# A change to a kernel

A Trainium2 kernel in raw Bass. Each change is traced through the code before it is run; then its result is given, and at the end why.

## The inputs

The reference program's inputs, by name, type and shape:

~~~text
L0_attn_x: float32 [8, 512, 128]
L0_attn_w_qkv: float32 [384, 128]
L0_attn_w_proj: float32 [128, 128]
L0_attn_b_proj: float32 [128]
L0_ffn_gamma: float32 [128]
L0_ffn_beta: float32 [128]
L0_ffn_Wg: float32 [8, 128]
L0_ffn_W1: float32 [8, 128, 512]
L0_ffn_b1: float32 [8, 512]
L0_ffn_W2: float32 [8, 512, 128]
L0_ffn_b2: float32 [8, 128]
L0_c: float32 [8, 128]
L0_wmod: float32 [128, 768]
L1_attn_Wq: float32 [128, 128]
L1_attn_bq: float32 [128]
L1_attn_Wk: float32 [128, 128]
L1_attn_bk: float32 [128]
L1_attn_Wv: float32 [128, 1024]
L1_attn_bv: float32 [1024]
L1_attn_gamma: float32 [128]
L1_attn_beta: float32 [128]
L1_ffn_gate_w: float32 [8, 128]
L1_ffn_expert_w: float32 [8, 128, 128]
L1_c: float32 [8, 128]
L1_wmod: float32 [128, 768]
~~~

## The kernel

This version passes the check below. Parts that the changes do not touch are left out, as marked.

~~~python
import concourse.bass as bass
from concourse import mybir
from contextlib import ExitStack
f32 = mybir.dt.float32
bf16 = mybir.dt.bfloat16
i32 = mybir.dt.int32
ALU = mybir.AluOpType
ACT = mybir.ActivationFunctionType
AX = mybir.AxisListType
P = 128
B, S, D = 8, 512, 128
PAIRS = B // 2
NT = 2 * S // P
QL = S // NT
NC = S // P
EPS = 1e-5
E = 8
F = 512
FC = F // P
H0, DH0 = 16, 8
H1, DH1 = 8, 16
KX = DH0 * H0 + H0
KS = 6 * DH1
KM = KS + 12
HEADS, GROUPS = B * H1, 2 * B
TILES = 2 * NT + E - 1
TG = (TILES + 3) // 4
HR = 6
WR = 5
W2AT = F + FC
ROW = W2AT + FC * D
PR = 2
BUFB = 17920
def tiles_of(g):
    return range(4 * g, min(4 * g + 4, TILES))
def on_pool(i, j):
    return j % 2 == 0
POOL_TILES = [(i, j) for i in (2, 3) for j in range(NT) if on_pool(i, j)]
def halves(i):
    return 2 if i == PAIRS - 1 else 1
def group(n):
    b, k = divmod(n, 2)
    return (2 * PAIRS - 2 + k, b - (2 * PAIRS - 2)) if n >= 4 * (PAIRS - 1) else (b, k)
def same_rows(n):
    return n - 3 if n == 4 * (PAIRS - 1) + 1 else n - 4
ORDERS = {
# ... lines 47 to 147 left out
    "DVE": """
        an1.0.0 pc.0.0 an2.0.0 an1.1.0 ps.0.0 aph.0.0 apk.0.0 apk.0.1 akx.0.0 anm.0.0 anm.0.1 apr.0.0 an2.1.0 an1.2.0 bn1.0.0
        bn2.0.0 bn3.0.0 aph.1.0 bn4.0.0 apk.1.0 apk.1.1 akx.1.0 blm.0.0 anm.1.0 anm.1.1 blg.0.0 apr.1.0 an2.2.0 brk.0.0 bn1.1.0
        bgt.0.0 an1.3.0 aph.2.0 bgb.0.0 bn2.1.0 apk.2.0 apk.2.1 bn3.1.0 akx.2.0 anm.2.0 anm.2.1 bn4.1.0 apr.2.0 ps.1.0 an2.3.0
        bn1.2.0 blm.1.0 bn2.2.0 bn3.2.0 aph.3.0 blg.1.0 bgt.1.0 brk.1.0 apk.3.0 bgb.1.0 apk.3.1 akx.3.0 anm.3.0 anm.3.1 bn4.2.0
        apr.3.0 pvw.0.0 blm.2.0 ps.2.0 bn1.3.0 bn2.3.0 bn3.3.0 bcm.0.0 blg.2.0 bgt.2.0 bcm.0.1 brk.2.0 bcm.0.2 bcm.0.3 bcb.0.0
# ... lines 154 to 193 left out
PAIRED = {"pc", "pm", "pr", "atr", "aq", "akv", "akx", "anm", "aot", "apr", "btr", "blg", "brk", "bgb", "ctr", "cpq", "cpv", "s1",
          "mt", "fin", "fil", "dtr", "dlg", "rrk", "dx"}
def orders():
    order, use, unread, count = {}, {}, {}, {}
    for engine, text in ORDERS.items():
        order[engine] = []
        for word in text.split():
            word, own, us = word.partition("+") if "+" in word else word.partition("~")
            word, _, bank = word.partition("@")
            kind, i, j = word.split(".")
            it = kind, int(i), int(j)
            order[engine].append(it)
            if us:
                unread[it] = own == "+", int(us) / 10
            if bank:
                at = "pair" if kind in PAIRED else "one", int(bank)
                use[it] = at + (count.get(at, 0),)
                count[at] = count.get(at, 0) + 1
    return order, use, unread
class Own:
    def __init__(self, eng, sem):
        self.eng, self.sem, self.n = eng, sem, 0
    def count(self, ins):
        ins.then_inc(self.sem, 1)
        self.n += 1
    def wait(self, back=0):
        self.eng.wait_ge(self.sem, self.n - back)
    def link(self, ins):
        self.count(ins)
        self.wait()
def build(nc, io, out):
    ctx = ExitStack()
    with ctx:
        ctx.enter_context(nc.allow_non_contiguous_dma(reason="small weights, laid out by columns once"))
        def sb(name, shape, dt=f32):
            return ctx.enter_context(nc.sbuf_tensor(name, shape, dt))
        def sem(name):
            return ctx.enter_context(nc.semaphore(name))
        ORDER, USE, UNREAD = orders()
        OWN_NORMS = ("an1", "bn1", "bn3", "en1")
        NORMS = ("an1", "bn1", "bn3", "cn1", "cn3", "dn1", "en1")
        X = sb("X", [P, PAIRS * NT, D])
        modb = sb("modb", [P, 2, PAIRS, 4, D])
        identf = sb("identf", [P, P])
# ... lines 238 to 240 left out
        half = sb("half", [P, NT])
        epst = sb("epst", [P, NT])
        prio = sb("prio", [P, E])
        colm = sb("colm", [P, 2, 2, B])
# ... lines 245 to 250 left out
        dm2 = sb("dm2", [P, 1])
        dm3 = sb("dm3", [P, 1])
        st = sb("st", [P, len(NORMS), NT, 6])
        mom = sb("mom", [P, len(NORMS), NT, 2])
        rstd = sb("rstd", [P, len(NORMS), NT])
# ... lines 256 to 263 left out
        terms = sb("terms", [P, 2, 3, S], bf16)
        rest = sb("rest", [P, 2, S])
        modr = sb("modr", [P, 2, 2, D])
        vv = sb("vv", [P, 3, NC, H1, 32])
        mxs = sb("mxs", [P, 2, NC, 4])
        mxr = sb("mxr", [P, NC, 4])
        mxt = sb("mxt", [P, 2, NC, 12], bf16)
        PS = ctx.enter_context(nc.psum_tensor("PS", [P, 8, 512], f32))
        PSf = PS[:, :, :].rearrange("p b n -> p (b n)")
        def bank(b, n=1):
            return PSf[:, 512 * b:512 * (b + n)]
        class Area:
            def __init__(self, base, size):
                self.base, self.size, self.o = base, size, 0
            def take(self, *shape):
                n = 1
                for k in shape:
                    n *= k
                x = self.base[:, self.o:self.o + n]
                self.o += n
                assert self.o <= self.size, (self.o, self.size)
                if len(shape) == 1:
                    return x
                names = "abcdef"[:len(shape)]
                return x.rearrange("p (%s) -> p %s" % (" ".join(names), " ".join(names)), **dict(zip(names, shape)))
# ... lines 289 to 304 left out
        OT = ac.take(2, 8, 2, 64)
# ... lines 306 to 315 left out
        at = ab.o
# ... lines 317 to 322 left out
        sq, pm = ab.take(E, E), ab.take(NT, E)
# ... lines 324 to 331 left out
        before, thr = ab.take(E, E), ab.take(24)
# ... lines 333 to 351 left out
        stf = stk[:, :, :, :].rearrange("p k h n -> p (k h n)").bitcast(f32)
        cwide = stf[:, 0:1024].rearrange("p (l b q) -> p l b q", l=2, b=B)
        wmod = stf[:, 1024:1024 + 1536].rearrange("p (l n) -> p l n", l=2)
        wv_raw = stf[:, 3072:4096].rearrange("p (o j) -> p o j", j=8)
        bv_raw = stf[:, 4096:5120].rearrange("p (o j) -> p o j", j=8)
        cT, cs = (stf[:, 5120 + 16 * k:5136 + 16 * k].rearrange("p (l b) -> p l b", l=2) for k in range(2))
# ... lines 358 to 360 left out
        scr = terms[:, :, :, :].rearrange("p k t d -> p (k t d)").bitcast(f32)
        def dram(name, shape, dt=f32):
            return nc.dram_tensor(name, shape, dt, kind="Internal").ap()
        xs = [dram(f"slots_in{k}", [4 * TG * P, D]) for k in range(2)]
        yd = [dram(f"slots_out{k}", [4 * TG * P, D]) for k in range(2)]
        def slot_rows(buf, g, n):
            return buf[4 * P * g:4 * P * (g + 1)].rearrange("(p t) d -> p t d", p=P)[:, 0:n]
# ... lines 368 to 375 left out
        free = {"pair": [sem(f"banks{k}_free") for k in range(2)], "one": [sem(f"bank{k}_free") for k in range(3)]}
        s_silu, s_wx, s_mod, s_col, s_mod_c, s_pt, s_pv = (
            sem(n) for n in ("silu_exp", "c_wide", "mod_in_psum", "mod_cols", "mod_cols_in_psum", "mod_done", "v_weights"))
# ... lines 379 to 396 left out
        r_row, r_mod, r_oh, r_rank, r_et, r_pos, r_sc, r_xt, r_mm, r_sum, r_wd = (
            sem("r_" + n) for n in ("rows_in_psum", "modulated", "one_hot", "ranks", "tile_experts", "slots", "scattered", "slots_turned",
                                    "expert", "x", "weights_stored"))
# ... lines 400 to 404 left out
        def modrow(blk, pair, j):
            at = {(0, 2): 0, (0, 3): 1, (0, 4): 2, (0, 5): 3, (1, 0): 0, (1, 1): 1, (1, 2): 2, (1, 5): 3}[blk, j]
            return modb[:, blk, pair, at, :].unsqueeze(1).broadcast_to([P, NT, D])
        def tiles(buf, pair):
            return buf[:, pair * NT:pair * NT + NT, :]
        def over_experts(x):
            return x.unsqueeze(2).broadcast_to([P, NT, E])
        prio_b = prio[:, :].unsqueeze(1).broadcast_to([P, NT, E])
        def psum(kind, i=0, j=0):
            cls, n, _ = USE[kind, i, j]
            return bank(2 * n, 2) if cls == "pair" else bank(4 + n)
        def freed(kind, i=0, j=0):
            cls, n, _ = USE[kind, i, j]
            return free[cls][n]
        def granted(pe, kind, i=0, j=0):
            cls, n, k = USE[kind, i, j]
            if k:
                pe.wait_ge(free[cls][n], k)
        def emptied(eng, kind, i=0, j=0):
            cls, n, k = USE[kind, i, j]
            eng.wait_ge(free[cls][n], k + 1)
        def tokens4(ps, j):
            return ps[:, 512 * j:512 * j + 512].rearrange("p (t b q) -> p b t q", t=4, b=2)
        @block.sync
        def _(eng):
            def load_x(pair):
                eng.dma_start(tiles(X, pair), io["x"][pair]).then_inc(ldx[pair], 16)
# ... lines 432 to 446 left out
            def tile_weights(n):
                i, T = divmod(n, TILES)
                if T == 0:
                    eng.wait_ge(b_et, i + 1)
                if n >= WR:
                    eng.wait_ge(b_y, n - WR + 1)
                e = eng.value_load(et[i][0:1, T:T + 1], min_val=0, max_val=E - 1)
                eng.dma_start(ws[:, n % WR, :], io["experts"][bass.ds(e, 1)].rearrange("e p n -> p (e n)")).then_inc(w_in[n % WR], 16)
            for kind, i, j in ORDER["SP"]:
# ... lines 456 to 473 left out
                if kind == "ckp":
                    eng.wait_ge(b_cb, 1)
                    eng.wait_ge(s_pv, 1)
                    eng.wait_ge(s_pt, 3)
                    eng.wait_ge(s_kp, 1)
# ... lines 479 to 481 left out
                if kind == "cto":
                    eng.wait_ge(c_T, i + 1)
                    eng.wait_ge(c_t1, 2 * i + 2)
                    if i:
                        eng.wait_ge(s_in[(i - 1) % 2], 144 * ((i - 1) // 2 + 1))
                    eng.dma_start(split.rearrange("t j p n -> p t j n"), terms[:, :, :, :]).then_inc(t_out, 16)
                if kind == "cst":
                    eng.wait_ge(t_out, 16 * (i + 1))
                    if i >= 2:
                        eng.wait_ge(c_s2x, 32 * (i - 1))
                    def rows(t, j0, j1):
                        return split[t, j0:j1].rearrange("j (i h) n -> (j i) h n", h=H1)
# ... lines 494 to 535 left out
        def _(p):
# ... lines 537 to 565 left out
            for c0, cols in ((0, [[-DH0, H0], [0, DH0]]), (D, [[-DH0, H0]])):
                part = blockmask[:, c0:c0 + (D if c0 == 0 else H0)]
                own.wait()
                own.count(nc.gpsimd.affine_select(out=part, in_=part, compare_op=ALU.is_ge, fill=0.0, base=0,
                                                  pattern=cols, channel_multiplier=1))
                own.wait()
                own.count(nc.gpsimd.affine_select(out=part, in_=part, compare_op=ALU.is_ge, fill=0.0, base=DH0 - 1,
                                                  pattern=[[-s, n] for s, n in cols], channel_multiplier=-1))
            own.wait()
            nc.gpsimd.memset(dm3[:, :], 0.0).then_inc(consts, 1)
            tt = nc.gpsimd.tensor_tensor
            for kind, i, j in ORDER["POOL"]:
                if kind in NORMS:
                    n = NORMS.index(kind)
# ... lines 580 to 603 left out
                if kind == "anx":
                    p.wait_ge(s_pt, 1)
# ... lines 606 to 610 left out
                if kind == "bsc":
# ... lines 612 to 618 left out
                    for x in range(4 * j, 4 * j + 4):
                        k, t = divmod(x, NT)
                        nc.gpsimd.indirect_dma_start(
                            xs[i % 2], bass.IndirectOffsetOnAxis(ap=posi[i][:, k, t:t + 1], axis=0),
                            z2[:, t, :], None).then_inc(sc_out, 16)
                if kind == "bga":
                    if j == 0:
# ... lines 626 to 634 left out
                if kind == "cn2":
                    p.wait_ge(s_pt, 3)
# ... lines 637 to 639 left out
                if kind == "dmo":
                    if i == 0:
                        p.wait_ge(s_pt, 3)
                    p.wait_ge(d_z, i + 1)
                    z = zr[:, i]
                    own.link(tt(z, z, modr[:, i, 1, :].unsqueeze(1).broadcast_to([P, NT, D]), ALU.mult))
                    tt(z, z, modr[:, i, 0, :].unsqueeze(1).broadcast_to([P, NT, D]), ALU.add).then_inc(r_mod, 1)
                if kind == "rsc":
                    if j == 0:
                        p.wait_ge(r_pos, 1)
                        p.wait_ge(r_mod, 2)
                    for x in range(4 * j, 4 * j + 4):
                        k, t = divmod(x, NT)
                        nc.gpsimd.indirect_dma_start(
                            xs[0], bass.IndirectOffsetOnAxis(ap=posi[0][:, k, t:t + 1], axis=0), zr[:, k, t, :], None).then_inc(r_sc, 16)
                if kind == "rga":
                    if j == 0:
# ... lines 657 to 682 left out
        def _(a):
# ... lines 684 to 688 left out
            for kind, i, j in ORDER["ACT"]:
# ... lines 690 to 692 left out
                if kind == "pm":
                    a.wait_ge(s_mod, 2 * i + j + 1)
                    nc.scalar.copy(modb[:, i, 2 * j:2 * j + 2].rearrange("p r j d -> p r (j d)"),
                                   ps.rearrange("p (r n) -> p r n", r=2)).then_inc(freed(*it), 1)
                if kind == "atr":
                    if i == 0:
                        a.wait_ge(s_col, 1)
                    a.wait_ge(a_tr, i + 1)
                    if i:
                        a.wait_ge(a_pr, i)
                    for t in range(2):
                        for bb in range(2):
                            last = nc.scalar.activation(x4a[:, bb, 4 * t:4 * t + 4, :], tokens4(ps, t)[:, bb], ACT.Identity,
                                                        bias=colm[:, 0, 0, 2 * i + bb:2 * i + bb + 1],
                                                        scale=colm[:, 0, 1, 2 * i + bb:2 * i + bb + 1])
# ... lines 708 to 833 left out
                if kind == "dtr" and i >= 2:
# ... lines 835 to 837 left out
                    for t in range(2):
                        for bb in range(2):
                            last = nc.scalar.activation(x4[:, bb, 4 * t:4 * t + 4, :], tokens4(ps, t)[:, bb], ACT.Identity,
                                                        bias=colm[:, 1, 0, 2 * i + bb:2 * i + bb + 1],
                                                        scale=colm[:, 1, 1, 2 * i + bb:2 * i + bb + 1])
                    last.then_inc(freed(*it), 1)
                if kind == "dlt":
# ... lines 845 to 847 left out
                    for bb in range(2):
                        last = nc.scalar.activation(x4[:, bb, 4 * j:4 * j + 4, :], tokens4(ps, 0)[:, bb], ACT.Identity,
                                                    bias=colm[:, 1, 0, 2 * i + bb:2 * i + bb + 1],
                                                    scale=colm[:, 1, 1, 2 * i + bb:2 * i + bb + 1])
                    last.then_inc(freed(*it), 1)
        @block.vector
        def _(v):
            own = Own(v, own_v)
            tt = nc.vector.tensor_tensor
            v.wait_ge(s_silu, 1)
            own.link(nc.vector.tensor_scalar(cs[:, :, :], cs[:, :, :], 1.0, None, ALU.add))
            own.link(nc.vector.reciprocal(cs[:, :, :], cs[:, :, :]))
            own.link(tt(cs[:, :, :], cs[:, :, :], cT[:, :, :], ALU.mult))
            nc.vector.tensor_copy(cwide[:, :, :, :].rearrange("p l b q -> p (l b) q"),
                                  cs[:, :, :].rearrange("p l b -> p (l b)").unsqueeze(2).broadcast_to([P, 2 * B, QL]))\
                .then_inc(s_wx, 1)
# ... lines 864 to 868 left out
            def settle(j, blk):
                jm = {2: 0, 4: 2, 5: 3, 1: 1}[j] if blk == 0 else {1: 1, 2: 2, 5: 3}[j]
                mj = modb[:, blk, :, jm, :]
                if j in (1, 4):
                    own.count(nc.vector.tensor_scalar(mj, mj, 1.0, None, ALU.add))
                    return
                sgn = scr[:, 0:PAIRS * D].rearrange("p (r d) -> p r d", r=PAIRS)
                mag = scr[:, PAIRS * D:2 * PAIRS * D].rearrange("p (r d) -> p r d", r=PAIRS)
                own.wait()
                own.link(nc.vector.tensor_scalar(sgn, mj, 0.0, 2.0, ALU.is_ge, ALU.mult))
                own.link(nc.vector.tensor_scalar(mag, mj, -1.0, None, ALU.mult))
                own.link(tt(mag, mag, mj, ALU.max))
                own.link(nc.vector.tensor_scalar(mag, mag, 0.25, None, ALU.max))
                own.link(nc.vector.scalar_tensor_tensor(out=mj, in0=sgn, scalar=-1.0, in1=mag, op0=ALU.add, op1=ALU.mult))
            def stats(kind, i, src):
                if i:
                    v.wait_ge(rstd_ready[kind], i)
                for t in range(NT):
                    last = nc.vector.bn_stats(st[:, NORMS.index(kind), t, :], src[:, t, :])
                last.then_inc(stats_ready[kind], 1)
            def own_stats(kind, i, src, lo=0, hi=NT):
                n = NORMS.index(kind)
                s, m, d = st[:, n, lo:hi], mom[:, n, lo:hi], rstd[:, n, lo:hi]
                if i:
                    v.wait_ge(rstd_ready[kind], i)
                for t in range(hi - lo):
                    own.count(nc.vector.bn_stats(s[:, t, :], src[:, t, :]))
                own.wait()
                own.count(tt(m, s[:, :, 1:3], s[:, :, 4:6], ALU.add))
                own.link(tt(d, s[:, :, 1], s[:, :, 4], ALU.subtract))
                own.count(nc.vector.tensor_scalar(m[:, :, 0], m[:, :, 0], 0.5, None, ALU.mult))
                own.count(nc.vector.tensor_scalar(m[:, :, 1], m[:, :, 1], 1.0 / D, EPS, ALU.mult, ALU.add))
                own.link(nc.vector.scalar_tensor_tensor(out=d, in0=d, scalar=0.25, in1=d, op0=ALU.mult, op1=ALU.mult))
                tt(d, d, m[:, :, 1], ALU.add).then_inc(stats_ready[kind], 1)
            def normalise(kind, i, src, dst, done, lo=0, hi=NT):
                n = NORMS.index(kind)
                v.wait_ge(rstd_ready[kind], i + 1)
                if kind in OWN_NORMS:
                    own.wait()
                for t in range(lo, hi):
                    last = nc.vector.tensor_scalar(dst[:, t, :], src[:, t, :], mom[:, n, t, 0:1],
                                                   rstd[:, n, t:t + 1], ALU.subtract, ALU.mult)
                if done is None:
                    own.link(last)
                else:
                    last.then_inc(done, 1)
            g = gw
            def first_of_largest(p, t, oh):
                own.link(nc.vector.tensor_reduce(g[t], g[p], axis=AX.X, op=ALU.max))
                own.link(tt(g["w"], g[p], over_experts(g[t]), ALU.is_ge))
                own.link(tt(g["w"], g["w"], prio_b, ALU.mult))
                own.link(nc.vector.tensor_reduce(g["m1"], g["w"], axis=AX.X, op=ALU.max))
                own.link(tt(g[oh], g["w"], over_experts(g["m1"]), ALU.is_equal))
            for kind, i, j in ORDER["DVE"]:
# ... lines 923 to 925 left out
                if kind == "pc":
                    v.wait_ge(s_mod_c, 1)
                    c4 = ps[:, 0:4 * B].rearrange("p (l j b) -> p l j b", l=2, j=2)
                    own.count(nc.vector.tensor_copy(colm[:, :, 0, :], c4[:, :, 0, :]))
                    nc.vector.tensor_scalar(colm[:, :, 1, :], c4[:, :, 1, :], 1.0, None, ALU.add).then_inc(freed(*it), 1)
                    emptied(v, "pc")
                    nc.vector.tensor_copy(dm2[:, :], half[:, 0:1]).then_inc(s_col, 1)
                if kind == "ps":
                    for k in range(2):
                        emptied(v, "pm", i // 2, k)
                    for k in ((2, 4), (5,), (1, 2, 5))[i]:
                        settle(k, i // 2)
                    if i == 2:
                        emptied(v, "pr")
                        own.count(nc.vector.tensor_scalar(modr[:, :, 1, :], modr[:, :, 1, :], 1.0, None, ALU.add))
                    own.wait()
                    nc.vector.tensor_copy(dm2[:, :], half[:, 0:1]).then_inc(s_pt, 1)
                if kind == "pvw":
                    v.wait_ge(ld["v"], 32)
                    own.count(nc.vector.tensor_reduce(wqkv1[:, 2, :], wv_raw, axis=AX.X, op=ALU.add))
                    nc.vector.tensor_reduce(bv1[:, :], bv_raw, axis=AX.X, op=ALU.add).then_inc(s_pv, 1)
                if kind == "an1":
                    v.wait_ge(ldx[i], 16)
# ... lines 949 to 953 left out
                    normalise("an1", i, tiles(X, i), za, a_z)
# ... lines 955 to 987 left out
                if kind == "apr":
                    xt = tiles(X, i)
                    v.wait_ge(s_pt, 1)
# ... lines 991 to 998 left out
                if kind == "bn2":
                    if i == PAIRS - 1:
                        v.wait_ge(a_pr, PAIRS)
                    if i == 1:
                        v.wait_ge(zx, 32)
                    h = hb[i]
                    normalise("bn1", i, tiles(X, i), h, None)
                    v.wait_ge(s_pt, 1)
# ... lines 1007 to 1048 left out
                if kind == "brk":
                    v.wait_ge(b_rank, i + 1)
                    R = ps[:, 0:(NT + 1) * E].rearrange("p (t e) -> p t e", e=E)
# ... lines 1052 to 1073 left out
                if kind == "bcm":
# ... lines 1075 to 1081 left out
                    for t in (2 * j, 2 * j + 1):
                        own.wait(1)
                        own.count(nc.vector.scalar_tensor_tensor(out=yt[:, 0, t, :], in0=yt[:, 1, t, :],
                                                                 scalar=cc[:, i, 1, t:t + 1], in1=yt[:, 0, t, :],
                                                                 op0=ALU.mult, op1=ALU.add))
                if kind == "bcb":
                    xt = tiles(X, i)
                    v.wait_ge(s_pt, 2)
                    v.wait_ge(a_x, i + 1)
                    own.wait()
                    own.link(tt(yt[:, 0], yt[:, 0], modrow(0, i, 5), ALU.mult))
                    tt(xt, xt, yt[:, 0], ALU.add).then_inc(b_cb, 1)
# ... lines 1094 to 1099 left out
                    normalise("cn1", i, tiles(X, i), Hb, c_n2)
# ... lines 1101 to 1146 left out
                if kind in ("fin", "fil"):
                    if i:
                        v.wait_ge(c_x, i)
                    if i == 0:
                        v.wait_ge(b_cb, PAIRS)
                    v.wait_ge(c_fT, 2 * i + j + 1)
                    t = ps.rearrange("p (r h k) -> p r h k", r=8, h=4)
# ... lines 1154 to 1158 left out
                    if kind == "fil":
                        half_f, half_x = Fb[:, 4 * j:4 * j + 4, :], tiles(X, i)[:, 4 * j:4 * j + 4, :]
                        emptied(v, *it)
                        own.link(tt(half_f, half_f, modrow(1, i, 2)[:, 0:4], ALU.mult))
                        own.count(tt(half_x, half_x, half_f, ALU.add))
                if kind == "dw":
                    v.wait_ge(ld["e"], 16)
                    tt(expT, exp_raw, identf[:, :].unsqueeze(1).broadcast_to([P, E, D]), ALU.add).then_inc(d_w, 1)
                if kind == "dn1":
                    v.wait_ge(c_x, i + 1)
                    stats(kind, i, tiles(X, i))
                if kind == "en1":
                    own.wait()
                    own_stats(kind, 0, tiles(X, PAIRS - 1)[:, 4 * j:4 * j + 4], 4 * j, 4 * j + 4)
                if kind == "dn2":
                    if i:
                        v.wait_ge(d_tr, i)
                    normalise("dn1", i, tiles(X, i), zr[:, i] if i < 2 else zd, d_z)
                if kind == "dl2":
                    v.wait_ge(d_tr, i)
                    normalise("en1", j, tiles(X, i), zd, d_z, 4 * j, 4 * j + 4)
# ... lines 1180 to 1202 left out
                if kind == "rrk":
                    v.wait_ge(r_rank, 1)
                    R = ps[:, 0:(2 * NT + 1) * E].rearrange("p (t e) -> p t e", e=E)
# ... lines 1206 to 1227 left out
                if kind == "rds":
                    v.wait_ge(r_ga[i], 128)
                    own.link(tt(zr[:, i], zr[:, i], modrow(1, i, 5), ALU.mult))
# ... lines 1231 to 1238 left out
                if kind == "dy":
                    v.wait_ge(d_mm, NT * (i - 2) + j + 1)
                    if i > 2:
                        v.wait_ge(d_x, i - 2)
                    own.wait()
                    y, oh = psum("dx", i, j).rearrange("p (e d) -> p e d", e=E), ohd[i % 2][:, j, :]
                    sums = accd[:, j, :], part
                    for k in range(2):
                        own.count(nc.vector.tensor_scalar(sums[k], y[:, 4 * k], oh[:, 4 * k:4 * k + 1], None, ALU.mult))
                    for e in range(1, 4):
                        for k in range(2):
                            own.wait(1)
                            last = nc.vector.scalar_tensor_tensor(out=sums[k], in0=y[:, 4 * k + e], scalar=oh[:, 4 * k + e:4 * k + e + 1],
                                                                  in1=sums[k], op0=ALU.mult, op1=ALU.add)
                            if (e, k) != (3, 1):
                                own.count(last)
                    last.then_inc(freed("dx", i, j), 1)
                    own.wait()
                    emptied(v, "dx", i, j)
                    own.count(tt(sums[0], sums[0], sums[1], ALU.add))
                if kind == "ds":
                    lo, hi = NT * j // halves(i), NT * (j + 1) // halves(i)
                    xt, y = tiles(X, i)[:, lo:hi], accd[:, lo:hi]
                    v.wait_ge(d_sum, max(m for m, x in enumerate(POOL_TILES) if x < (i, hi)) + 1)
                    own.wait()
                    own.link(tt(y, y, modrow(1, i, 5)[:, lo:hi], ALU.mult))
                    tt(xt, xt, y, ALU.add).then_inc(d_x, 1)
        @block.tensor
        def _(pe):
# ... lines 1268 to 1271 left out
            def keep_busy(us, place):
                for _ in range(int(us / .23)):
                    nc.tensor.matmul(place, identb[:, :], rows, start=True, stop=True)
            def keep_busy_aside(us, it):
                _, gr, c = next((k for k in ORDER["PE"][ORDER["PE"].index(it):] if k[0] == "pv"), ("pv", len(values) // NC, 0))
                if c:
                    for _ in range(int(us / .23)):
                        nc.tensor.matmul(bank(7), nothing, rows, start=False, stop=False)
                else:
                    if gr:
                        pe.wait_ge(c_ot, gr)
                    keep_busy(us, bank(7))
            keep_busy(4.0, bank(7))
            for kind, i, j in ORDER["PE"]:
# ... lines 1286 to 1294 left out
                if kind == "pc":
                    pe.wait_ge(ld["mod"], 32)
                    pe.wait_ge(s_wx, 1)
                    for l, js in enumerate(((0, 1), (3, 4))):
                        for k, m in enumerate(js):
                            last = nc.tensor.matmul(ps[:, 16 * l + 8 * k:16 * l + 8 * k + 8], wmod[:, l, D * m:D * m + D],
                                                    cs[:, l, :], start=True, stop=True)
                    last.then_inc(s_mod_c, 1)
                if kind == "pm":
                    for r in (2 * j, 2 * j + 1):
                        lhs = cwide[:, i, 2 * r:2 * r + 2, :].rearrange("p b q -> p (b q)")
                        o = ps[:, 512 * (r % 2):512 * (r % 2) + 512]
                        if i == 0:
                            last = nc.tensor.matmul(o, lhs, wmod[:, 0, 2 * D:6 * D], start=True, stop=True)
                        else:
                            nc.tensor.matmul(o[:, 0:3 * D], lhs, wmod[:, 1, 0:3 * D], start=True, stop=True)
                            last = nc.tensor.matmul(o[:, 3 * D:4 * D], lhs, wmod[:, 1, 5 * D:6 * D], start=True, stop=True)
                    last.then_inc(s_mod, 1)
                if kind == "pr":
                    for r in range(2):
                        last = nc.tensor.matmul(ps[:, 512 * r:512 * r + 2 * D], cwide[:, 1, 2 * r:2 * r + 2, :].rearrange("p b q -> p (b q)"),
                                                wmod[:, 1, 3 * D:5 * D], start=True, stop=True)
                    last.then_inc(r_row, 1)
# ... lines 1318 to 1330 left out
                if kind == "rdx":
                    emptied(pe, "rxt", 0, j)
                    pe.wait_ge(rw_in[j % 2], 16 * sum(len(tiles_of(g)) for g in range(j % 2, j + 1, 2)))
                    for x, T in enumerate(tiles_of(j)):
                        last = nc.tensor.matmul(ps[:, P * x:P * x + P], xr[:, j % 2, P * x:P * x + P], wr[:, T % 8, :],
# ... lines 1336 to 1536 left out
_ASIS = ["L0_attn_b_proj", "L0_ffn_b2", "L0_wmod", "L1_attn_bv", "L1_attn_Wv", "L1_wmod"]
def laid_out(np, a):
    def per_head(w):
        return w.reshape(w.shape[:-1] + (H1, DH1)).swapaxes(-1, -2).reshape(w.shape)
# ... lines 1541 to 1554 left out
def kernel(**inputs):
# ... lines 1556 to 1561 left out
    for name, a in laid_out(_np, inputs).items():
        a = _np.ascontiguousarray(a)
        arrays[f"in_{name}_dram"] = a
        io[name] = nc.dram_tensor(f"in_{name}_dram", a.shape, _mybir.dt.from_np(a.dtype), kind="ExternalInput").ap()
    out = nc.dram_tensor("out_0_dram", (B, S, D), _mybir.dt.float32, kind="ExternalOutput").ap()
# ... lines 1567 to 1570 left out
~~~

## The check

Each version is built for the chip and then run in the instruction-level simulator with its race detector on. The run must end, and the outputs must be finite and agree with the reference within bounds. A version can fail by a data race, a semaphore race, a deadlock, NaN or inf, wrong values, a read of memory that it has not written, or a refusal by the build. The simulator fills memory that was never written with NaN and refuses most reads of bytes that still belong to an earlier tile. The race detector takes semaphore waits and drains, with what follows from them, as order. Queue order serves between TensorE's matmuls and transposes, except in the row-tile case below; on another engine it does not order a compute instruction's write after an earlier compute instruction's read, whatever the distance. It also counts as data races, when nothing orders them, two engines on one PSUM bank and 32-partition quadrant, reads included; two matmuls from different row tiles of one tiling mode into one bank and quadrant; and two Pool instructions in which different Q7 cores both read or both write the same 16 partitions, the cores being counted from each operand's start partition. A wait on an engine's compute instruction covers its earlier compute instructions. Most reads of SBUF or PSUM bytes last written under another tensor's name are refused, padding included.

## Change 1, to the kernel above

~~~diff
--- before.py
+++ after.py
@@ -43,6 +43,7 @@
     return (2 * PAIRS - 2 + k, b - (2 * PAIRS - 2)) if n >= 4 * (PAIRS - 1) else (b, k)
 def same_rows(n):
     return n - 3 if n == 4 * (PAIRS - 1) + 1 else n - 4
+ROWS = (2, 3, 4, 5), (0, 1, 2, 5)
 ORDERS = {
     "PE": """
         pc.0.0@0 pm.0.0@1~37 pm.0.1@0 atr.0.0@1 aq.0.0@0~18 akv.0.0@1 akv.0.1@0~15 akx.0.0@1~32 anm.0.0@0~7 anm.0.1@1
@@ -146,11 +147,11 @@
         ex.60.0 pvo.14.0 ex.60.1 ex.60.2 ex.60.3 ex.61.0 ex.61.1 ex.61.2 ex.61.3 ex.62.0 ex.62.1 ex.62.2 ex.62.3 ex.63.0 ex.63.1
         ex.63.2 dlt.3.0 ex.63.3 pvo.15.0 dlt.3.1""",
     "DVE": """
-        an1.0.0 pc.0.0 an2.0.0 an1.1.0 ps.0.0 aph.0.0 apk.0.0 apk.0.1 akx.0.0 anm.0.0 anm.0.1 apr.0.0 an2.1.0 an1.2.0 bn1.0.0
+        an1.0.0 pc.0.0 an2.0.0 an1.1.0 aph.0.0 apk.0.0 apk.0.1 akx.0.0 anm.0.0 anm.0.1 apr.0.0 an2.1.0 an1.2.0 bn1.0.0
         bn2.0.0 bn3.0.0 aph.1.0 bn4.0.0 apk.1.0 apk.1.1 akx.1.0 blm.0.0 anm.1.0 anm.1.1 blg.0.0 apr.1.0 an2.2.0 brk.0.0 bn1.1.0
-        bgt.0.0 an1.3.0 aph.2.0 bgb.0.0 bn2.1.0 apk.2.0 apk.2.1 bn3.1.0 akx.2.0 anm.2.0 anm.2.1 bn4.1.0 apr.2.0 ps.1.0 an2.3.0
+        bgt.0.0 an1.3.0 aph.2.0 bgb.0.0 bn2.1.0 apk.2.0 apk.2.1 bn3.1.0 akx.2.0 anm.2.0 anm.2.1 bn4.1.0 apr.2.0 an2.3.0
         bn1.2.0 blm.1.0 bn2.2.0 bn3.2.0 aph.3.0 blg.1.0 bgt.1.0 brk.1.0 apk.3.0 bgb.1.0 apk.3.1 akx.3.0 anm.3.0 anm.3.1 bn4.2.0
-        apr.3.0 pvw.0.0 blm.2.0 ps.2.0 bn1.3.0 bn2.3.0 bn3.3.0 bcm.0.0 blg.2.0 bgt.2.0 bcm.0.1 brk.2.0 bcm.0.2 bcm.0.3 bcb.0.0
+        apr.3.0 pvw.0.0 blm.2.0 bn1.3.0 bn2.3.0 bn3.3.0 bcm.0.0 blg.2.0 bgt.2.0 bcm.0.1 brk.2.0 bcm.0.2 bcm.0.3 bcb.0.0
         cn1.0.0 bgb.2.0 cn2.0.0 bn4.3.0 cn3.0.0 blm.3.0 cn4.0.0 bcm.1.0 cpq.0.0 cpv.0.0 bcm.1.1 bcm.1.2 blg.3.0 bgt.3.0 cpv.1.0
         bcm.1.3 bcb.1.0 cpq.1.0 cn1.1.0 brk.3.0 cn2.1.0 mx.0.0 bgb.3.0 mx.0.1 mx.1.0 cn3.1.0 mx.1.1 mx.2.0 mx.2.1 mx.3.0 mx.3.1
         msp.0.0 mx.4.0 mx.4.1 mtc.0.0 mx.5.0 mx.5.1 mx.6.0 mx.6.1 mx.7.0 cn4.1.0 mx.7.1 msp.1.0 mx.8.0 mx.8.1 bcm.2.0 mx.9.0
@@ -232,6 +233,7 @@
         ORDER, USE, UNREAD = orders()
         OWN_NORMS = ("an1", "bn1", "bn3", "en1")
         NORMS = ("an1", "bn1", "bn3", "cn1", "cn3", "dn1", "en1")
+        PLACE = {"an1": 0, "bn1": 1, "bn3": 2, "cn1": 3, "cn3": 4, "dn1": 0, "en1": 1}
         X = sb("X", [P, PAIRS * NT, D])
         modb = sb("modb", [P, 2, PAIRS, 4, D])
         identf = sb("identf", [P, P])
@@ -241,7 +243,7 @@
         half = sb("half", [P, NT])
         epst = sb("epst", [P, NT])
         prio = sb("prio", [P, E])
-        colm = sb("colm", [P, 2, 2, B])
+        modc = sb("modc", [P, 2, 6, B])
         cols = sb("cols", [P, 2 * E + 6])
         wgT, gateT, bqk = cols[:, 0:E], cols[:, E:2 * E], cols[:, 2 * E + 4:2 * E + 6]
         gam0, bet0, gam1, bet1 = (cols[:, 2 * E + k:2 * E + k + 1] for k in range(4))
@@ -250,9 +252,9 @@
         rd1 = sb("rd1", [P, 2, 8, 4])
         dm2 = sb("dm2", [P, 1])
         dm3 = sb("dm3", [P, 1])
-        st = sb("st", [P, len(NORMS), NT, 6])
-        mom = sb("mom", [P, len(NORMS), NT, 2])
-        rstd = sb("rstd", [P, len(NORMS), NT])
+        st = sb("st", [P, 1 + max(PLACE.values()), NT, 6])
+        mom = sb("mom", [P, 1 + max(PLACE.values()), NT, 2])
+        rstd = sb("rstd", [P, 1 + max(PLACE.values()), NT])
         wa = sb("wa", [P, NT, D])
         xTa = sb("xTa", [P, NT * P])
         bufa = sb("bufa", [P, 6144])
@@ -350,7 +352,7 @@
         qst = [stk[:, k] for k in range(2)]
         kst = [stk[:, 2 + k] for k in range(2)]
         stf = stk[:, :, :, :].rearrange("p k h n -> p (k h n)").bitcast(f32)
-        cwide = stf[:, 0:1024].rearrange("p (l b q) -> p l b q", l=2, b=B)
+        colw = stf[:, 0:8 * B].rearrange("p (k l j b) -> p k l j b", k=2, l=2, j=2)
         wmod = stf[:, 1024:1024 + 1536].rearrange("p (l n) -> p l n", l=2)
         wv_raw = stf[:, 3072:4096].rearrange("p (o j) -> p o j", j=8)
         bv_raw = stf[:, 4096:5120].rearrange("p (o j) -> p o j", j=8)
@@ -358,7 +360,6 @@
         zero = hb2[:, :, :, :].rearrange("p k t d -> p (k t d)")[:, 0:4 * TG * D // 2]
         hb = [stf[:, 6144:6144 + NT * D].rearrange("p (t d) -> p t d", t=NT), hb2[:, 0], hb2[:, 1], wa[:, :, :]]
         kpat = rest[0:12, :, :].rearrange("p t n -> p (t n)").bitcast(bf16).rearrange("p (h n) -> p h n", h=4)
-        scr = terms[:, :, :, :].rearrange("p k t d -> p (k t d)").bitcast(f32)
         def dram(name, shape, dt=f32):
             return nc.dram_tensor(name, shape, dt, kind="Internal").ap()
         xs = [dram(f"slots_in{k}", [4 * TG * P, D]) for k in range(2)]
@@ -374,8 +375,8 @@
         stats_ready = {k: sem("stats_ready_" + k) for k in NORMS}
         rstd_ready = {k: sem("rstd_ready_" + k) for k in NORMS}
         free = {"pair": [sem(f"banks{k}_free") for k in range(2)], "one": [sem(f"bank{k}_free") for k in range(3)]}
-        s_silu, s_wx, s_mod, s_col, s_mod_c, s_pt, s_pv = (
-            sem(n) for n in ("silu_exp", "c_wide", "mod_in_psum", "mod_cols", "mod_cols_in_psum", "mod_done", "v_weights"))
+        s_silu, s_cs, s_mod, s_col, s_mod_c, s_pv = (
+            sem(n) for n in ("silu_exp", "silu", "mod_in_psum", "mod_cols", "mod_cols_in_psum", "v_weights"))
         (a_z, a_tr, a_q, a_pq, a_kv, a_pk, a_kvx, a_num, a_oT, a_pr, a_xb, a_x) = (
             sem("a_" + n) for n in ("z", "tr", "q", "phi_q", "kv", "phi_k", "kvx", "num", "oT", "proj", "biased", "x"))
         (b_z, b_tr, b_lg, b_ex, b_mask, b_rank, b_et, b_pos, b_xt, b_mm, b_y, b_cb, b_gt, b_gT, b_gb, sc_out) = (
@@ -403,8 +404,7 @@
         r_out = [sem(f"r_y_stored{k}") for k in range(2)]
         block = ctx.enter_context(nc.Block())
         def modrow(blk, pair, j):
-            at = {(0, 2): 0, (0, 3): 1, (0, 4): 2, (0, 5): 3, (1, 0): 0, (1, 1): 1, (1, 2): 2, (1, 5): 3}[blk, j]
-            return modb[:, blk, pair, at, :].unsqueeze(1).broadcast_to([P, NT, D])
+            return modb[:, blk, pair, ROWS[blk].index(j), :].unsqueeze(1).broadcast_to([P, NT, D])
         def tiles(buf, pair):
             return buf[:, pair * NT:pair * NT + NT, :]
         def over_experts(x):
@@ -474,7 +474,7 @@
                 if kind == "ckp":
                     eng.wait_ge(b_cb, 1)
                     eng.wait_ge(s_pv, 1)
-                    eng.wait_ge(s_pt, 3)
+                    eng.wait_ge(s_mod_c, 1)
                     eng.wait_ge(s_kp, 1)
                     for k in range(2):
                         for g in range(2):
@@ -576,7 +576,7 @@
             tt = nc.gpsimd.tensor_tensor
             for kind, i, j in ORDER["POOL"]:
                 if kind in NORMS:
-                    n = NORMS.index(kind)
+                    n = PLACE[kind]
                     s, m, d = st[:, n], mom[:, n], rstd[:, n]
                     p.wait_ge(stats_ready[kind], i + 1)
                     if kind == "en1":
@@ -602,7 +602,7 @@
                     nc.gpsimd.affine_select(out=kpat, in_=kpat, compare_op=ALU.not_equal, fill=-1.0, base=-8,
                                             pattern=[[-1, 4], [0, S]], channel_multiplier=1).then_inc(s_kp, 1)
                 if kind == "anx":
-                    p.wait_ge(s_pt, 1)
+                    emptied(p, "pm", 0, i // 2)
                     p.wait_ge(ld["bc"], 16)
                     p.wait_ge(a_z, i + 1)
                     own.link(tt(gb128, bproj, modb[:, 0, i, 0, :], ALU.mult))
@@ -633,13 +633,13 @@
                             yt[:, k, t, :], None, yd[i % 2],
                             bass.IndirectOffsetOnAxis(ap=posi[i][:, k, t:t + 1], axis=0)).then_inc(ga_in[j], 16)
                 if kind == "cn2":
-                    p.wait_ge(s_pt, 3)
+                    emptied(p, "pm", 1, i // 2)
                     p.wait_ge(c_n2, i + 1)
                     own.link(tt(Hb[:, :, :], Hb[:, :, :], modrow(1, i, 1), ALU.mult))
                     tt(Hb[:, :, :], Hb[:, :, :], modrow(1, i, 0), ALU.add).then_inc(c_h, 1)
                 if kind == "dmo":
                     if i == 0:
-                        p.wait_ge(s_pt, 3)
+                        emptied(p, "pr")
                     p.wait_ge(d_z, i + 1)
                     z = zr[:, i]
                     own.link(tt(z, z, modr[:, i, 1, :].unsqueeze(1).broadcast_to([P, NT, D]), ALU.mult))
@@ -703,8 +703,8 @@
                     for t in range(2):
                         for bb in range(2):
                             last = nc.scalar.activation(x4a[:, bb, 4 * t:4 * t + 4, :], tokens4(ps, t)[:, bb], ACT.Identity,
-                                                        bias=colm[:, 0, 0, 2 * i + bb:2 * i + bb + 1],
-                                                        scale=colm[:, 0, 1, 2 * i + bb:2 * i + bb + 1])
+                                                        bias=modc[:, 0, 0, 2 * i + bb:2 * i + bb + 1],
+                                                        scale=modc[:, 0, 1, 2 * i + bb:2 * i + bb + 1])
                     last.then_inc(freed(*it), 1)
                 if kind == "aq":
                     if i:
@@ -838,8 +838,8 @@
                     for t in range(2):
                         for bb in range(2):
                             last = nc.scalar.activation(x4[:, bb, 4 * t:4 * t + 4, :], tokens4(ps, t)[:, bb], ACT.Identity,
-                                                        bias=colm[:, 1, 0, 2 * i + bb:2 * i + bb + 1],
-                                                        scale=colm[:, 1, 1, 2 * i + bb:2 * i + bb + 1])
+                                                        bias=modc[:, 1, 3, 2 * i + bb:2 * i + bb + 1],
+                                                        scale=modc[:, 1, 4, 2 * i + bb:2 * i + bb + 1])
                     last.then_inc(freed(*it), 1)
                 if kind == "dlt":
                     a.wait_ge(d_tr, i + j + 1)
@@ -847,8 +847,8 @@
                     x4 = xTd[i % 2].rearrange("p (t b q) -> p b t q", b=2, t=NT)
                     for bb in range(2):
                         last = nc.scalar.activation(x4[:, bb, 4 * j:4 * j + 4, :], tokens4(ps, 0)[:, bb], ACT.Identity,
-                                                    bias=colm[:, 1, 0, 2 * i + bb:2 * i + bb + 1],
-                                                    scale=colm[:, 1, 1, 2 * i + bb:2 * i + bb + 1])
+                                                    bias=modc[:, 1, 3, 2 * i + bb:2 * i + bb + 1],
+                                                    scale=modc[:, 1, 4, 2 * i + bb:2 * i + bb + 1])
                     last.then_inc(freed(*it), 1)
         @block.vector
         def _(v):
@@ -857,37 +857,20 @@
             v.wait_ge(s_silu, 1)
             own.link(nc.vector.tensor_scalar(cs[:, :, :], cs[:, :, :], 1.0, None, ALU.add))
             own.link(nc.vector.reciprocal(cs[:, :, :], cs[:, :, :]))
-            own.link(tt(cs[:, :, :], cs[:, :, :], cT[:, :, :], ALU.mult))
-            nc.vector.tensor_copy(cwide[:, :, :, :].rearrange("p l b q -> p (l b) q"),
-                                  cs[:, :, :].rearrange("p l b -> p (l b)").unsqueeze(2).broadcast_to([P, 2 * B, QL]))\
-                .then_inc(s_wx, 1)
+            tt(cs[:, :, :], cs[:, :, :], cT[:, :, :], ALU.mult).then_inc(s_cs, 1)
             own.count(nc.vector.memset(vx[:, :, :, D:132], 1.0))
             for bb in range(2):
                 own.count(nc.vector.memset(vv[:, bb, :, :, DH1:DH1 + 1], 1.0))
                 own.count(nc.vector.memset(vv[:, bb, :, :, DH1 + 1:32], 0.0))
             own.link(nc.vector.memset(mask[:, NT, :], 0.0))
-            def settle(j, blk):
-                jm = {2: 0, 4: 2, 5: 3, 1: 1}[j] if blk == 0 else {1: 1, 2: 2, 5: 3}[j]
-                mj = modb[:, blk, :, jm, :]
-                if j in (1, 4):
-                    own.count(nc.vector.tensor_scalar(mj, mj, 1.0, None, ALU.add))
-                    return
-                sgn = scr[:, 0:PAIRS * D].rearrange("p (r d) -> p r d", r=PAIRS)
-                mag = scr[:, PAIRS * D:2 * PAIRS * D].rearrange("p (r d) -> p r d", r=PAIRS)
-                own.wait()
-                own.link(nc.vector.tensor_scalar(sgn, mj, 0.0, 2.0, ALU.is_ge, ALU.mult))
-                own.link(nc.vector.tensor_scalar(mag, mj, -1.0, None, ALU.mult))
-                own.link(tt(mag, mag, mj, ALU.max))
-                own.link(nc.vector.tensor_scalar(mag, mag, 0.25, None, ALU.max))
-                own.link(nc.vector.scalar_tensor_tensor(out=mj, in0=sgn, scalar=-1.0, in1=mag, op0=ALU.add, op1=ALU.mult))
             def stats(kind, i, src):
                 if i:
                     v.wait_ge(rstd_ready[kind], i)
                 for t in range(NT):
-                    last = nc.vector.bn_stats(st[:, NORMS.index(kind), t, :], src[:, t, :])
+                    last = nc.vector.bn_stats(st[:, PLACE[kind], t, :], src[:, t, :])
                 last.then_inc(stats_ready[kind], 1)
             def own_stats(kind, i, src, lo=0, hi=NT):
-                n = NORMS.index(kind)
+                n = PLACE[kind]
                 s, m, d = st[:, n, lo:hi], mom[:, n, lo:hi], rstd[:, n, lo:hi]
                 if i:
                     v.wait_ge(rstd_ready[kind], i)
@@ -901,7 +884,7 @@
                 own.link(nc.vector.scalar_tensor_tensor(out=d, in0=d, scalar=0.25, in1=d, op0=ALU.mult, op1=ALU.mult))
                 tt(d, d, m[:, :, 1], ALU.add).then_inc(stats_ready[kind], 1)
             def normalise(kind, i, src, dst, done, lo=0, hi=NT):
-                n = NORMS.index(kind)
+                n = PLACE[kind]
                 v.wait_ge(rstd_ready[kind], i + 1)
                 if kind in OWN_NORMS:
                     own.wait()
@@ -925,21 +908,18 @@
                     ps = psum(*it)
                 if kind == "pc":
                     v.wait_ge(s_mod_c, 1)
-                    c4 = ps[:, 0:4 * B].rearrange("p (l j b) -> p l j b", l=2, j=2)
-                    own.count(nc.vector.tensor_copy(colm[:, :, 0, :], c4[:, :, 0, :]))
-                    nc.vector.tensor_scalar(colm[:, :, 1, :], c4[:, :, 1, :], 1.0, None, ALU.add).then_inc(freed(*it), 1)
+                    c, sgn, mag = ps[:, 0:12 * B].rearrange("p (l j b) -> p l j b", l=2, j=6), colw[:, 0], colw[:, 1]
+                    gains = c[:, :, 2:6:3, :]
+                    own.count(nc.vector.tensor_copy(modc[:, :, 0:4:3, :], c[:, :, 0:4:3, :]))
+                    own.count(nc.vector.tensor_scalar(modc[:, :, 1:5:3, :], c[:, :, 1:5:3, :], 1.0, None, ALU.add))
+                    own.count(nc.vector.tensor_scalar(sgn, gains, 0.0, 2.0, ALU.is_ge, ALU.mult))
+                    own.count(nc.vector.tensor_scalar(mag, gains, -1.0, None, ALU.mult))
+                    own.wait()
+                    nc.vector.tensor_tensor(mag, mag, gains, ALU.max).then_inc(freed(*it), 1)
                     emptied(v, "pc")
-                    nc.vector.tensor_copy(dm2[:, :], half[:, 0:1]).then_inc(s_col, 1)
-                if kind == "ps":
-                    for k in range(2):
-                        emptied(v, "pm", i // 2, k)
-                    for k in ((2, 4), (5,), (1, 2, 5))[i]:
-                        settle(k, i // 2)
-                    if i == 2:
-                        emptied(v, "pr")
-                        own.count(nc.vector.tensor_scalar(modr[:, :, 1, :], modr[:, :, 1, :], 1.0, None, ALU.add))
-                    own.wait()
-                    nc.vector.tensor_copy(dm2[:, :], half[:, 0:1]).then_inc(s_pt, 1)
+                    own.link(nc.vector.tensor_scalar(mag, mag, 0.25, None, ALU.max))
+                    nc.vector.scalar_tensor_tensor(out=modc[:, :, 2:6:3, :], in0=sgn, scalar=-1.0, in1=mag, op0=ALU.add,
+                                                   op1=ALU.mult).then_inc(s_col, 1)
                 if kind == "pvw":
                     v.wait_ge(ld["v"], 32)
                     own.count(nc.vector.tensor_reduce(wqkv1[:, 2, :], wv_raw, axis=AX.X, op=ALU.add))
@@ -987,7 +967,7 @@
                     last.then_inc(freed(*it), 1)
                 if kind == "apr":
                     xt = tiles(X, i)
-                    v.wait_ge(s_pt, 1)
+                    emptied(v, "pm", 0, i // 2)
                     v.wait_ge(a_pr, i + 1)
                     tt(za, ps.rearrange("p (t d) -> p t d", t=NT), modrow(0, i, 2), ALU.mult).then_inc(freed(*it), 1)
                     emptied(v, "apr", i)
@@ -1003,7 +983,7 @@
                         v.wait_ge(zx, 32)
                     h = hb[i]
                     normalise("bn1", i, tiles(X, i), h, None)
-                    v.wait_ge(s_pt, 1)
+                    emptied(v, "pm", 0, i // 2)
                     own.link(tt(h, h, modrow(0, i, 4), ALU.mult))
                     own.link(tt(h, h, modrow(0, i, 3), ALU.add))
                 if kind == "bn3":
@@ -1086,7 +1066,7 @@
                                                                  op0=ALU.mult, op1=ALU.add))
                 if kind == "bcb":
                     xt = tiles(X, i)
-                    v.wait_ge(s_pt, 2)
+                    emptied(v, "pm", 0, i // 2)
                     v.wait_ge(a_x, i + 1)
                     own.wait()
                     own.link(tt(yt[:, 0], yt[:, 0], modrow(0, i, 5), ALU.mult))
@@ -1159,6 +1139,7 @@
                     if kind == "fil":
                         half_f, half_x = Fb[:, 4 * j:4 * j + 4, :], tiles(X, i)[:, 4 * j:4 * j + 4, :]
                         emptied(v, *it)
+                        emptied(v, "pm", 1, 1)
                         own.link(tt(half_f, half_f, modrow(1, i, 2)[:, 0:4], ALU.mult))
                         own.count(tt(half_x, half_x, half_f, ALU.add))
                 if kind == "dw":
@@ -1227,6 +1208,7 @@
                     tt(posi[0], row, slot, ALU.bitwise_or).then_inc(r_pos, 1)
                 if kind == "rds":
                     v.wait_ge(r_ga[i], 128)
+                    emptied(v, "pm", 1, 0)
                     own.link(tt(zr[:, i], zr[:, i], modrow(1, i, 5), ALU.mult))
                     tt(tiles(X, i), tiles(X, i), zr[:, i], ALU.add).then_inc(r_sum, 1)
                 if kind == "dx":
@@ -1260,6 +1242,7 @@
                     lo, hi = NT * j // halves(i), NT * (j + 1) // halves(i)
                     xt, y = tiles(X, i)[:, lo:hi], accd[:, lo:hi]
                     v.wait_ge(d_sum, max(m for m, x in enumerate(POOL_TILES) if x < (i, hi)) + 1)
+                    emptied(v, "pm", 1, 1)
                     own.wait()
                     own.link(tt(y, y, modrow(1, i, 5)[:, lo:hi], ALU.mult))
                     tt(xt, xt, y, ALU.add).then_inc(d_x, 1)
@@ -1294,27 +1277,23 @@
                     keep_busy(us, ps[:, 0:512])
                 if kind == "pc":
                     pe.wait_ge(ld["mod"], 32)
-                    pe.wait_ge(s_wx, 1)
-                    for l, js in enumerate(((0, 1), (3, 4))):
-                        for k, m in enumerate(js):
-                            last = nc.tensor.matmul(ps[:, 16 * l + 8 * k:16 * l + 8 * k + 8], wmod[:, l, D * m:D * m + D],
-                                                    cs[:, l, :], start=True, stop=True)
+                    pe.wait_ge(s_cs, 1)
+                    for l in range(2):
+                        for j6 in range(6):
+                            at = 8 * (6 * l + j6)
+                            last = nc.tensor.matmul(ps[:, at:at + 8], wmod[:, l, D * j6:D * j6 + D], cs[:, l, :], start=True, stop=True)
                     last.then_inc(s_mod_c, 1)
-                if kind == "pm":
-                    for r in (2 * j, 2 * j + 1):
-                        lhs = cwide[:, i, 2 * r:2 * r + 2, :].rearrange("p b q -> p (b q)")
-                        o = ps[:, 512 * (r % 2):512 * (r % 2) + 512]
-                        if i == 0:
-                            last = nc.tensor.matmul(o, lhs, wmod[:, 0, 2 * D:6 * D], start=True, stop=True)
-                        else:
-                            nc.tensor.matmul(o[:, 0:3 * D], lhs, wmod[:, 1, 0:3 * D], start=True, stop=True)
-                            last = nc.tensor.matmul(o[:, 3 * D:4 * D], lhs, wmod[:, 1, 5 * D:6 * D], start=True, stop=True)
-                    last.then_inc(s_mod, 1)
-                if kind == "pr":
-                    for r in range(2):
-                        last = nc.tensor.matmul(ps[:, 512 * r:512 * r + 2 * D], cwide[:, 1, 2 * r:2 * r + 2, :].rearrange("p b q -> p (b q)"),
-                                                wmod[:, 1, 3 * D:5 * D], start=True, stop=True)
-                    last.then_inc(r_row, 1)
+                if kind in ("pm", "pr"):
+                    pe.wait_ge(s_col, 1)
+                    layer, rows2, js = (i, (2 * j, 2 * j + 1), ROWS[i]) if kind == "pm" else (1, (0, 1), (3, 4))
+                    for r in rows2:
+                        for n, j6 in enumerate(js):
+                            at = 512 * (r % 2) + D * n
+                            for k in range(2):
+                                last = nc.tensor.matmul(ps[QL * k:QL * k + QL, at:at + D],
+                                                        modc[:, layer, j6, 2 * r + k:2 * r + k + 1].broadcast_to([P, QL]),
+                                                        identf[:, :], start=True, stop=True)
+                    last.then_inc(s_mod if kind == "pm" else r_row, 1)
                 if kind == "rrk":
                     pe.wait_ge(r_oh, 1)
                     nc.tensor.matmul(ps[:, 0:(2 * NT + 1) * E], upper, ohr.rearrange("p t e -> p (t e)"), start=True, stop=False)
~~~

### Trace

**1. Hunks in order.**
- `ROWS = (2, 3, 4, 5), (0, 1, 2, 5)` is new and replaces the dictionary in `modrow`.
- DVE order: `ps.0.0`, `ps.1.0` and `ps.2.0` go.
- `PLACE` maps seven norms onto five places; `st`, `mom` and `rstd` shrink from 7 to 5.
- `colm` becomes `modc` [P, 2, 6, B]. `cwide` becomes `colw`, stf[0:64]. `scr` goes.
- `s_wx` becomes `s_cs`, and `s_pt` goes.
- SP `ckp` waits for `s_mod_c` in place of `s_pt`.
- Pool `anx`, `cn2` and `dmo` wait with `emptied`.
- ACT `atr`, `dtr` and `dlt` take bias and scale from `modc`.
- DVE: preamble shortened, `settle` gone, `pc` rewritten. `apr`, `bn2`, `bcb`, `fil`, `rds` and `ds` wait with `emptied`.
- PE: `pc` makes 12 column blocks; `pm` and `pr` broadcast columns through `identf`.

**2. PE `pc`.** `at = 8 * (6 * l + j6)`: first 0, middle (l=1, j6=0) 48, last (1, 5) 88, ending at 96. `wmod` is 1536 / 2 = 768 = 6·128 wide, so the last slice 640:768 fits. Stationary [128, 128] and moving [128, 8] are both f32. The DVE view is 12·8 = 96 columns, the same range. Each product is a one-shot group; by the Trainium skill's PSUM page, `first_mm` clears bits and not data, so the twelve results stand side by side.

**3. DVE `pc`, values.** Slice 0:4:3 is {0, 3}, 1:5:3 is {1, 4} and 2:6:3 is {2, 5}. The shifts are copied, the scales get +1, and the gates get (2·[x≥0]−1)·max(|x|, 0.25), the arithmetic of `settle`. Old `settle` treated layer 0 rows 2, 4, 5 and layer 1 rows 1, 2, 5; `modr` row 1 (j 4) got +1. All of these are now covered once. Is any +1 applied twice? The old `tensor_scalar` on `modr` and the `ps` calls are gone, so no.

**4. DVE `pc`, hazards.** `colw` has 2·2·2·8 = 64 floats, equal to `8 * B`, and each half matches [P, 2, 2, 8]. `own.wait()` after four counts orders `mag` and `sgn` before the `max`. That `max` reads one PSUM operand, `gains`, and one SBUF operand, which is legal. It increments the free semaphore, `emptied(v, "pc")` waits for it, and the next operation is linked. The last write increments `s_col` and follows the waited `modc` writes, so waiting for `s_col` covers all six rows.

**5. Does `pm` wait in a cycle?** PE begins with `pc`, `pm.0.0@1`, `pm.0.1@0`. `s_col` needs DVE `pc`, which needs `s_mod_c` from PE `pc`, already issued. DVE runs `an1.0` before it, which as printed needs the load. `pm.0.1` also needs pair 0 freed, done by the `max`. No cycle appears.

**6. PE `pm` layout.** QL = 512 / 8 = 64. First trip r=0, n=0, k=0 writes partitions 0:64, columns 0:128; k=1 writes 64:128. Last, r=3, n=3, k=1: partitions 64:128, columns 512+384 to 1024. Output[q, d] = modc[d, 2r+k], the value for that batch. `pr` gives columns 0:256 of each bank, as before. Do the two output halves collide? They are different column tiles with all 128 rows in each, and different quadrants. The PSUM page states that different column tiles may access one bank at the same time; only row tiles may not. Clearing in quadrants 2 and 3 does not touch 0 and 1.

**7. Operands of `pm`.** A [P, 1] column broadcast to 64 is a free step of 0 as stationary, with the partition dimension intact; `identf` is f32 like it. Is `identf` complete at `pm.0.0`? Its writer and PE's opening waits (1268 to 1271) are left out. Pool's constants end with the memset incrementing `consts`, but which wait PE holds is not printed. This stays open.

**8. Who orders `modb` now?** ACT's copy writes pairs 2j and 2j+1 and increments the semaphore of `pm.i.j`; `emptied` waits for k+1. Can another increment meet it? A later user is granted only after k+1 increments, so the count is this copy's.
- Pool `anx` i: `pm 0, i//2`, i=0→0, i=3→1.
- DVE `apr`, `bn2`, `bcb`: the same index.
- Pool `cn2`: `pm 1, i//2`.
- `fil` is pair 3: `pm 1, 1`. `rds` has pairs 0 and 1: `pm 1, 0`. `ds` has pairs 2 and 3: `pm 1, 1`.
- `dmo`: `emptied(p, "pr")` at i=0; i=1 follows on the same queue.

Uses in the hidden parts of `fin` and in Pool's residual work are not visible. Pool has passed `cn2`'s wait by then.

**9. `ROWS` index.** Layer 0: 2→0, 3→1, 4→2, 5→3. Layer 1: 0→0, 1→1, 2→2, 5→3. These equal the old dictionary and the `js` order in `pm`. ACT's `modc[:, 1, 3]` and `[:, 1, 4]` equal the old layer 1 `colm` pair.

**10. Places 0: `an1` then `dn1`.** `dn1.0` has no `rstd_ready` wait at i=0 and writes `st[:, 0]`. The last readers of that place are DVE's add and subtract of `an1.3`; the subtract is linked and covers the add. Pool's work on `an1.3` was waited for by `normalise`, `rstd_ready` ≥ 4. Pool then writes `mom` and `rstd` after `stats_ready["dn1"]` ≥ 1. DVE's `normalise` of `an1.3` reads those, and it precedes the `bn_stats` whose completion Pool waits for. A wait on an engine's compute instruction covers its earlier compute instructions, so this WAR is ordered.

**11. Place 1: `bn1` then `en1`.** `bn1.3` is normalised with `done` None, hence `own.link(last)`, and `en1` begins with `own.wait()`. The halves lo:hi index 0:4 and 4:8 of the same place. `bn1.3` is long past on DVE at that point. The only sharers are these two pairs.

**12. `stk` reuse.** `ckp` waits `b_cb` ≥ 1, `s_pv` and `s_mod_c` ≥ 1. `wmod` and `cs` are read only by PE `pc` now, which `s_mod_c` covers. `colw` is touched only by DVE `pc`, before `b_cb`. Was `s_pt` protecting something else? It covered `modb`, which SP does not touch, and `scr`, which no longer exists.

**13. Preamble.** `s_cs` hangs on the final product into `cs`; the memsets that follow write other tensors. PE waits for `s_cs`. Later `own.wait` calls use the counter as built, so the removed counts leave no gap.

**14. Space.** `modc` adds 64 floats, 256 B; `st`, `mom` and `rstd` lose 2·8·9 floats, 576 B. The total falls by 320 B.

**15. Weighing.** No printed line leads to a failure. The riskiest new access is `pm.0.0` reading `modc` and `identf`: `pe.wait_ge(s_col, 1)` closes the first, while the second rests on hidden opening waits. Next is `modb` read directly after ACT's copy, closed by the `emptied` lines. The forecast is a pass, with the remaining doubt on `identf` and on unseen `modrow` uses.

Verdict before the run: it passes the check (chance of passing: 80 in 100).

### Result

The version passed the check.

## Why change 1 passed

A near version was refused by the build:

~~~text
AssertionError: ran out of SBUF while allocating tensor mxr (dt.float32[128, 4, 4]); need 64B, have 32B (base=229312, top=229344)
  line 1543, in kernel: build(nc, io, out)
  line 270, in build: mxr = sb("mxr", [P, NC, 4])
  line 230, in sb: return ctx.enter_context(nc.sbuf_tensor(name, shape, dt))
~~~

From that version to this one (the hunks that bear on the fault; one other is left out):

~~~diff
--- before.py
+++ after.py
@@ -234,4 +234,5 @@
         OWN_NORMS = ("an1", "bn1", "bn3", "en1")
         NORMS = ("an1", "bn1", "bn3", "cn1", "cn3", "dn1", "en1")
+        PLACE = {"an1": 0, "bn1": 1, "bn3": 2, "cn1": 3, "cn3": 4, "dn1": 0, "en1": 1}
         X = sb("X", [P, PAIRS * NT, D])
         modb = sb("modb", [P, 2, PAIRS, 4, D])
@@ -252,7 +253,7 @@
         dm2 = sb("dm2", [P, 1])
         dm3 = sb("dm3", [P, 1])
-        st = sb("st", [P, len(NORMS), NT, 6])
-        mom = sb("mom", [P, len(NORMS), NT, 2])
-        rstd = sb("rstd", [P, len(NORMS), NT])
+        st = sb("st", [P, 1 + max(PLACE.values()), NT, 6])
+        mom = sb("mom", [P, 1 + max(PLACE.values()), NT, 2])
+        rstd = sb("rstd", [P, 1 + max(PLACE.values()), NT])
         wa = sb("wa", [P, NT, D])
         xTa = sb("xTa", [P, NT * P])
@@ -576,5 +577,5 @@
             for kind, i, j in ORDER["POOL"]:
                 if kind in NORMS:
-                    n = NORMS.index(kind)
+                    n = PLACE[kind]
                     s, m, d = st[:, n], mom[:, n], rstd[:, n]
                     p.wait_ge(stats_ready[kind], i + 1)
@@ -867,8 +868,8 @@
                     v.wait_ge(rstd_ready[kind], i)
                 for t in range(NT):
-                    last = nc.vector.bn_stats(st[:, NORMS.index(kind), t, :], src[:, t, :])
+                    last = nc.vector.bn_stats(st[:, PLACE[kind], t, :], src[:, t, :])
                 last.then_inc(stats_ready[kind], 1)
             def own_stats(kind, i, src, lo=0, hi=NT):
-                n = NORMS.index(kind)
+                n = PLACE[kind]
                 s, m, d = st[:, n, lo:hi], mom[:, n, lo:hi], rstd[:, n, lo:hi]
                 if i:
@@ -884,5 +885,5 @@
                 tt(d, d, m[:, :, 1], ALU.add).then_inc(stats_ready[kind], 1)
             def normalise(kind, i, src, dst, done, lo=0, hi=NT):
-                n = NORMS.index(kind)
+                n = PLACE[kind]
                 v.wait_ge(rstd_ready[kind], i + 1)
                 if kind in OWN_NORMS:
~~~

SBUF space is where this change could most easily have broken. `modc` holds 2·6·8 floats, 384 B per partition, against 128 B for `colm`: 256 B more. The near version kept seven places in `st`, `mom` and `rstd`, and the builder stopped at `mxr`: "need 64B, have 32B (base=229312, top=229344)". With the 192 B of `mxt` still to come it would have ended at 229568, 224 B over. `PLACE` cuts seven places to five and saves 2·8·(6+2+1)·4 = 576 B, so the end is 228992, 352 B below the top. The limit comes from the message.

The saving is sound only if the sharers never overlap. `dn1` takes `an1`'s place after `normalise` has waited for `rstd_ready` of `an1`, and Pool touches it only after `stats_ready["dn1"]`, which follows those reads on DVE. `en1` takes `bn1`'s place after `own.link(last)` of `bn1` and its own `own.wait()`. Pool, `stats`, `own_stats` and `normalise` all index by `PLACE[kind]`, so writer and reader agree.

On a chip. No chip run of this version is shown, and a pass in the simulator leaves that open.

The trace in hindsight. The forecast was right. Step 14 had the right saving, 576 − 256 = 320 B, but no absolute total; the message shows that without the 576 B the build fails, and steps 10 and 11 close the sharing that pays for it. Step 12 is false in "`wmod` and `cs` are read only by PE `pc` now": the DVE preamble also reads `cs`, in `nc.vector.reciprocal(cs[:, :, :], cs[:, :, :])` and the product with `cT`, before `s_cs`. Its account of `s_pt` is also incomplete: `s_pt` ≥ 3 followed `emptied` for every `pm` and for `pr`, so it also kept `ckp` behind PE's old reads of `cwide` and `wmod` in `stk`. `pm` and `pr` now read `modc` and `identf`. Step 7 left `identf` open, its writer and PE's opening waits being left out; the pass settles that for the checker. Step 8 guessed in "Pool has passed `cn2`'s wait by then", since the Pool order and some `modrow` uses are not printed. Step 10 leaned on Pool's partly hidden norm code.

To carry over. When a change enlarges an SBUF tensor in a nearly full kernel and pays for it by letting two norms share a place, add up the bytes to the limit, then check for each sharer that every engine's last access of the old one is waited for before the first write of the new one.
